# A change to a kernel

A Trainium2 kernel in raw Bass. Each change is traced through the code before it is run; then its result is given, and at the end why.

## The inputs

From the reference program:

~~~python
kernel_name = 'mk_flamingo_gated_d1_seqx_r4_4389c5'
~~~

The reference program's inputs, by name, type and shape:

~~~text
x: float32 [8, 256, 256]
ctx_1024: float32 [8, 256, 256]
mask_BxS2_bf1: bool [8, 256]
mask_BxSxS2_bf1: bool [8, 256, 256]
g_xattn: float32 [1]
g_ffn: float32 [1]
L0_xattn_Wq: float32 [256, 256]
L0_xattn_Wk: float32 [256, 256]
L0_xattn_Wv: float32 [256, 256]
L0_xattn_Wo: float32 [256, 256]
L0_xattn_bo: float32 [256]
L0_ffn_clip_x: float32 [1]
L0_ffn_clip_down: float32 [1]
L0_ffn_w_gate: float32 [704, 256]
L0_ffn_w_up: float32 [704, 256]
L0_ffn_w_down: float32 [256, 704]
~~~

## The kernel

This version passes the check below. Parts that the changes do not touch are left out, as marked.

~~~python
from contextlib import ExitStack
import concourse.bass as bass
from concourse import mybir
P = 128
ALU = mybir.AluOpType
ACT = mybir.ActivationFunctionType
AX = mybir.AxisListType
F32 = mybir.dt.float32
BF16 = mybir.dt.bfloat16
U8 = mybir.dt.uint8
I8 = mybir.dt.int8
MAGIC = 12582912.0
QMAX = 127.0
MASKED = 1e30
EPS = 1e-5
class Chain:
    def __init__(self, engine, sem):
        self.engine, self.sem, self.base, self.n = engine, sem, 0, 0
# ... lines 19 to 24 left out
    def step(self, instruction):
        self.then(instruction)
        self.wait()
    def loop(self, i, per_iteration):
        self.before = self.base + self.n
# ... lines 30 to 34 left out
def flamingo_block(nc, x, ctx_in, mask_rows, mask_full, g_xattn, g_ffn, Wq, Wk, Wv, Wo, bo,
                   clip_x, clip_down, w_gate, w_up, w_down, out):
    B, S, E = x.shape
    I = w_gate.shape[0]
    H = 16
    D = E // H
    EC = E // P
    QC = S // P
    NT = B * QC
    T = B * S
    IC = -(-I // P)
# ... lines 46 to 49 left out
    KR = 6 * D
    KM = KR + 2
    HH = H // 2
    NB = S // 32
    NCH = 4
    CW = T // NCH
    CT = CW // P
# ... lines 57 to 60 left out
    DVE_AT = {("row_max", 0): 3 * H + 12, ("turn", 1): H + 4, ("rec", 1): H + 5, ("back", 1): H + 9,
# ... lines 62 to 71 left out
    SCALE = float(D) ** -0.5
    assert E == 2 * P and S == 2 * P and D == 16 and CW == 512
# ... lines 74 to 77 left out
    with ExitStack() as stack:
        def sb(name, shape, dt=F32):
            return stack.enter_context(nc.sbuf_tensor(name, shape, dt))
        def pb(name, shape, dt=F32):
            return stack.enter_context(nc.psum_tensor(name, shape, dt))
        def sem(name):
            return stack.enter_context(nc.semaphore(name))
        x_rows = sb("x_rows", [P, NT, E])
        w_t = sb("w_t", [P, 4, EC, E])
        v_all = sb("v_all", [P, NT, E])
# ... lines 88 to 97 left out
        ident_f = sb("ident_f", [P, P])
        ident_b = sb("ident_b", [P, P], BF16)
        ones_f = sb("ones_f", [P, P])
        tg_bo = sb("tg_bo", [P, E])
        wd_scale = sb("wd_scale", [P, E])
# ... lines 103 to 105 left out
        max_parts = sb("max_parts", [HH, 2, 2, S], BF16)
        rec = sb("rec", [P, 2, NB])
        stats1 = sb("stats1", [P, 2, QC, 6])
        mv1 = sb("mv1", [P, 2, QC, 2])
# ... lines 110 to 120 stand in the diff
        mask_all = sb("mask_all", [P, 1])
        full_rows = sb("full_rows", [P, 1], mybir.dt.int32)
        pad_u8 = sb("pad_u8", [NT, P], U8)
# ... lines 124 to 129 left out
        w_scale = sb("w_scale", [P, 2 * IC + EC])
        w_inv = sb("w_inv", [P, 2 * IC + EC])
        w_scale_x = sb("w_scale_x", [P, 2 * IC])
# ... lines 133 to 136 left out
        k_st = big[:, words:2 * words].bitcast(BF16).rearrange("p (a h s) -> p a h s", a=2, h=H)
# ... lines 138 to 153 left out
        turned = part(2 * S, True).rearrange("p (g j r) -> p g j r", g=2, j=NB)
        att = part(S).rearrange("p (j g d) -> p j g d", j=NB, g=2)
        att_t = part(2 * EC * S).rearrange("p (a c s) -> p a c s", a=2, c=EC)
# ... lines 157 to 162 stand in the diff
        up_scaled = part(CW)
        h_int = wgu_rows[:].rearrange("p g c e -> p (g c e)").bitcast(I8).rearrange(
            "p (b c t) -> p b c t", b=B, c=IC)
# ... lines 166 to 168 left out
        bank_a = pb("bank_a", [P, 3, 512])
        bank_b = pb("bank_b", [P, 4, 512])
        bank_o = pb("bank_o", [P, 512])
        bank_m = bank_a[:, 2]
        spare = (bank_o, bank_m)
# ... lines 174 to 181 left out
        idents, consts, ones_rows = sem("idents"), sem("consts"), sem("ones_rows")
# ... lines 183 to 187 left out
        stats_done, rstd_done, xn_ready = sem("stats_done"), sem("rstd_done"), sem("xn_ready")
# ... lines 189 to 196 left out
        diag_ready, diag_done, wd_scale_ready = sem("diag_ready"), sem("diag_done"), sem("wd_scale_ready")
# ... lines 198 to 201 left out
        pv_done, turn_done = sem("pv_done"), sem("turn_done")
# ... lines 203 to 205 left out
        out_scaled_done = sem("out_scaled_done")
        means_done, hat_done = sem("means_done"), sem("hat_done")
        row_done = sem("row_done")
# ... lines 209 to 214 stand in the diff
        pad_zero, h_scale_ready = sem("pad_zero"), sem("h_scale_ready")
        h_int_ready, hq_ready = sem("h_int_ready"), sem("hq_ready")
        down_done, y_scaled, x2_stored = sem("down_done"), sem("y_scaled"), sem("x2_stored")
        out_last, summed, row_sum, stored_act = sem("out_last"), sem("summed"), sem("row_sum"), sem("stored_act")
        dve_chain, pool_chain = sem("dve_chain"), sem("pool_chain")
        G, CLIP, TG, EXPC, SIG = (scal[:, n:n + 2] for n in (0, 2, 4, 6, 8))
        AMAX, S_X, INV_X, HMAX, S_H, INV_H, OUT_S, PSUM_, PALL, TMP, TMP2 = (scal[:, n:n + 1] for n in range(10, 21))
        block = stack.enter_context(nc.Block())
        def tiles(b):
            return slice(QC * b, QC * b + QC) if isinstance(b, int) else bass.ds(b * QC, QC)
        def tile(t):
            return slice(t, t + 1) if isinstance(t, int) else bass.ds(t, 1)
# ... lines 227 to 230 left out
        def ring_bank(b, what):
            return bank_a[:, ring_of(b).index(what) % 3]
        def ring_free(b, what, known):
            ring = ring_of(b)
            i = ring.index(what)
            while True:
# ... lines 237 to 249 left out
                if before and before[0] == "out" and known >= (1, 2, 1)[before[1]]:
                    return out_scaled_done, QC * b + (-1, -2, 0)[before[1]]
# ... lines 252 to 268 left out
        def hats(n):
            return v_all[:, n * CT:(n + 1) * CT].rearrange("p t e -> p (t e)")
        def alone(engine):
            engine.sem_inc(carrier, 1)
        def pairs(engine, first, last, step):
            with engine.Fori(0, (last - first + 1) // 2) as i:
# ... lines 275 to 277 left out
        def _(sp):
# ... lines 279 to 305 left out
            def stack_load(b, p, quarter):
                h = slice(4 * quarter, 4 * quarter + 4)
# ... lines 308 to 311 left out
            def max_rows(b, p, half):
                sp.wait_ge(mp_done, 2 * b + half + 1)
                for k in range(2):
                    sp.dma_start(q_st[KR + k:KR + k + 1, p, HH * half:HH * half + HH],
                                 max_parts[:, half, k]).then_inc(max_in[half], 16)
            for b in range(B):
# ... lines 318 to 330 left out
                if 2 <= b <= 5:
                    first, half = divmod(b - 2, 2)
                    sp.wait_ge(parts_out[first], 32)
                    stack_load(first, first, 2 * half)
                    stack_load(first, first, 2 * half + 1)
            def step(b, p, i=None, ahead=True, after=True):
                max_rows(b, p, 1)
                if isinstance(b, int) and b < 2:
                    sp.wait_ge(parts_out[p], 16 + 16 * B // 2)
                for quarter in range(4):
                    if quarter == 2 and ahead:
                        max_rows(b + 1, 1 - p, 0)
                    if after:
                        sp.wait_ge(s_done, H * b + 4 * quarter + 4)
                        stack_load(b + 2, p, quarter)
# ... lines 346 to 350 left out
            sp.wait_ge(scale_ready, 1)
# ... lines 352 to 363 left out
        def _(pool):
            chain = Chain(pool, pool_chain)
            pool.memset(ident_f[:], 0.0).then_inc(idents, 1)
            pool.memset(ident_b[:], 0.0).then_inc(idents, 1)
            pool.wait_ge(idents, 2)
# ... lines 369 to 392 stand in the diff
            def lo_parts(b, p):
                for w in range(2):
                    pool.wait_ge(mid_done, 2 * b + w + 1)
                    pool.tensor_tensor(parts[:, p, w, LO[w]], resid[:, p, w], parts[:, p, w, MID[w]],
                                       ALU.subtract).then_inc(lo_done, 1)
# ... lines 398 to 404 stand in the diff
                chain.loop(i, 10)
                project(i * 2, 0)
                project(i * 2 + 1, 1)
# ... lines 408 to 410 left out
            for f in range(EC):
                for k in range(EC):
                    cols = slice(k * P, (k + 1) * P)
                    done = pool.tensor_copy(w_rows[:, 0, f, cols].rearrange("p (n g d) -> p n g d", n=4, g=2),
                                            w_rows[:, 3, f, cols].rearrange("p (g n d) -> p n g d", g=2, n=4))
            done.then_inc(wo_ordered, 1)
            def v_copy(b, p):
                alone(pool)
                pool.tensor_copy(v_cur[:, p, :, :, 0:D],
                                 v_all[:, tiles(b)].rearrange("p c (h d) -> p c h d", h=H)).then_inc(v_ready, 1)
            def max_split(b, half):
                pool.wait_ge(mf_done, 2 * b + half + 1)
                alone(pool)
                chain.step(pool.tensor_copy(max_parts[:, half, 0], max_f[:, half]))
                pool.tensor_tensor(max_parts[:, half, 1], max_f[:, half], max_parts[:, half, 0],
                                   ALU.subtract).then_inc(mp_done, 1)
            def second_rstd(b, p):
                pool.wait_ge(means_done, b + 1)
                alone(pool)
                rstd(newton[:, 2], mv2_now[:, p, :, 1], newton[:, 0], newton[:, 1], rs2[:, tiles(b)]).then_inc(rs2_ready, 1)
            def hat(b, p):
                pool.wait_ge(v_ready, b + 1)
                chain.step(pool.tensor_scalar(minus_mean[:, p], mv2_now[:, p, :, 0], -1.0, 0.0, ALU.mult, ALU.add))
                pool.wait_ge(rs2_ready, b + 2)
                for c in range(QC):
                    t = tile(b * QC + c)
                    done = pool.tensor_scalar(v_all[:, t].squeeze(1), x_rows[:, t].squeeze(1), minus_mean[:, p, c:c + 1],
                                              rs2[:, t], ALU.add, ALU.mult)
                done.then_inc(hat_done, 1)
            def residual(b, c):
                pool.wait_ge(x_res_ready, b + 1)
                pool.wait_ge(out_scaled_done, QC * b + c + 1)
                t = tile(b * QC + c)
                pool.tensor_tensor(x_rows[:, t].squeeze(1), x_rows[:, t].squeeze(1), out_scaled[:, c], ALU.add
                                   ).then_inc(x2_done, 1)
            def scale_heads(b, pair):
# ... lines 447 to 449 left out
                pool.tensor_tensor(att[:].rearrange("p j g d -> p g j d"), turned[:, :, :, 0:D],
                                   rec[:].unsqueeze(3).to_broadcast([P, 2, NB, D]), ALU.mult).then_inc(scaled_done, 1)
            def add_bias(b):
                pool.tensor_tensor(x_rows[:, tiles(b)], x_rows[:, tiles(b)],
                                   tg_bo[:].unsqueeze(1).to_broadcast([P, QC, E]), ALU.add
                                   ).then_inc(x_res_ready, 1)
            def step(b, p):
                if b:
                    pool.wait_ge(max_in[1], 32 * b)
                max_split(b, 1)
                if b >= 3:
                    hat(b - 3, 1 - p)
                if b:
                    scale_heads(b - 1, 1)
                    pool.wait_ge(pv_done, GROUPS * b)
                v_copy(b + 1, 1 - p)
                if b >= 2:
                    residual(b - 2, 1)
                add_bias(b)
                pool.wait_ge(max_in[0], 32 * (b + 1))
                max_split(b + 1, 0)
                if b:
                    residual(b - 1, 0)
                scale_heads(b, 0)
                if 2 <= b < B - 2:
                    second_rstd(b - 2, p)
# ... lines 476 to 483 left out
            pool.wait_ge(tg_ready, 1)
            pool.wait_ge(v_stored, B + 1)
            for b in range(B - 1):
# ... lines 487 to 505 stand in the diff
            pool.wait_ge(pad_zero, 2)
            def over_scale(n):
                pool.tensor_scalar(x_int[:, n].rearrange("p t e -> p (t e)"), hats(n), INV_X, 0.0, ALU.mult, ALU.add
# ... lines 509 to 515 stand in the diff
                for m, c in enumerate(POOL_CHUNKS):
                    pool.wait_ge(silu_done, n * IC + c + 4)
                    pool.wait_ge(up_copied, 2 * n + m + 2)
                    pool.tensor_tensor(h_all[:, c, n * CW:(n + 1) * CW], up_scaled[:], silu[:, 1], ALU.mult
                                       ).then_inc(pool_h_done, 1)
            pool.wait_ge(x2_stored, 16 * ONTO)
            for b in range(ONTO):
                pool.wait_ge(y_scaled, b + 5)
                pool.dma_start(out_dram[:, tiles(b)], v_all[:, tiles(b)], accum_op=ALU.add).then_inc(summed, 16)
            for b in range(ONTO, B - 1):
                pool.wait_ge(y_scaled, b + 5)
                pool.tensor_tensor(x_rows[:, tiles(b)], x_rows[:, tiles(b)], v_all[:, tiles(b)], ALU.add
                                   ).then_inc(row_sum, 1)
        @block.scalar
        def _(act):
# ... lines 531 to 535 left out
            def weight_copy(n):
                act.wait_ge(w_tr, n + 1)
                src = spare[n % 2][:].rearrange("p (c f) -> p c f", c=EC)
                if n < 2:
                    for c in range(EC):
                        done = act.activation(w_t[:, n, c].rearrange("p (d h) -> p d h", d=D),
                                              src[:, c].rearrange("p (h d) -> p d h", d=D), ACT.Copy)
                else:
                    done = act.activation(w_t[:, n], src, ACT.Copy)
                done.then_inc(w_ready, 1)
            def xt_copy(b, p):
                act.wait_ge(xt_done, b + 1)
                act.activation(xn_t[:, p], bank_b[:, p], ACT.Copy).then_inc(xn_t_ready, 1)
            def project(b, p, j, ahead=True, pieces=(0, 0, 0), middle=None, first=None):
                for w, done in enumerate((q_done, k_done)):
# ... lines 551 to 553 left out
                    act.activation(parts[:, p, w, HI[w]], bank_a[:, w], ACT.Copy).then_inc(hi_done, 1)
# ... lines 555 to 560 left out
                for w in range(2):
                    act.wait_ge(res_done, 2 * b + w + 3)
                    act.activation(parts[:, p, w, MID[w]], resid[:, p, w], ACT.Copy).then_inc(mid_done, 1)
                    if w == 0:
                        act.wait_ge(v_done, b + 1)
                        act.activation(v_all[:, tiles(b)], bank_o[:].rearrange("p (c e) -> p c e", c=QC), ACT.Copy
# ... lines 567 to 577 left out
            def max_copy(b, half, start=False):
                act.wait_ge(mt_done, 2 * b + half + 1)
                if not start:
                    act.wait_ge(mp_done, 2 * b + half - 1)
                src = bank_m if start and not half else ring_bank(b - 1 + half, "max_tr" if half else "next_max_tr")
                act.activation(max_f[:, half], src[0:HH, 0:S], ACT.Copy).then_inc(mf_done, 1)
# ... lines 584 to 586 left out
            def round_weights(first, last):
                if last > first:
                    act.wait_ge(w_scaled, 1)
                for rows, whole, n, r in weight_pieces[first:last]:
                    act.activation(whole, rows, ACT.Copy, scale=w_inv[0:r, n:n + 1]).then_inc(w_rounded, 1)
            def widen_weights(whole, to, rounded):
                act.wait_ge(w_rounded, rounded)
                act.activation(to, whole, ACT.Copy).then_inc(w_whole, 1)
# ... lines 595 to 609 left out
            def mask_biases(b):
                act.wait_ge(mask_in, 16)
                t = bass.ds(b * (2 * QC), 2 * QC)
                act.activation(mask_bias[:, t], mask_u8[:, t], ACT.Identity, scale=MASKED, bias=minus_masked[:]
# ... lines 614 to 619 left out
            act.activation(EXPC, CLIP, ACT.Exp, scale=-1.0).then_inc(tanhs, 1)
# ... lines 621 to 626 left out
            def exp(b, h):
# ... lines 628 to 630 left out
                act.activation(probabilities(h), ring_bank(b, ("exp", h)).rearrange("p (c s) -> p c s", c=QC), ACT.Exp,
                               scale=SCALE).then_inc(exp_done, 1)
            def scaled_out(b, c, bank):
# ... lines 634 to 637 left out
                act.activation(out_scaled[:, c], bank[:, 0:E], ACT.Copy, scale=gate_x[:, t:t + 1]
                               ).then_inc(out_scaled_done, 1)
            def ffn_weights(n):
                act.wait_ge(wq_tr, n + 1)
                bank = bank_b[:, n % 2].bitcast(BF16)
                if n < 9:
                    c = 2 * (n - 6)
                    w = 2 if n < 8 else 1
                    act.activation(wd_t[:, c:c + w], bank[:, 0:w * E].rearrange("p (c e) -> p c e", c=w),
                                   ACT.Copy).then_inc(wq_ready, 1)
                else:
                    act.activation(wd_t[0:ILAST, IC - 1], bank[0:ILAST, 0:E], ACT.Copy).then_inc(wq_ready, 1)
# ... lines 650 to 656 left out
            def step(b, p, ahead=True):
                if b == 0:
                    act.wait_ge(parts_out[0], 16 + 16 * B // 2)
                for h in range(H):
                    exp(b, h)
                    for what, of, _ in at_head(ACT_AT if ahead else ACT_LAST, h, b, p, b, ahead):
                        other(what, b, of, b == 0)
                    weights_beside(b, h)
            for b in range(7):
                step(b, b % 2)
            step(7, 1, ahead=False)
# ... lines 668 to 673 stand in the diff
            for c in range(QC):
                t = (B - 1) * QC + c
# ... lines 676 to 688 stand in the diff
            def silus(n, copy=True):
                for c in range(IC):
                    u = n * IC + c
# ... lines 692 to 694 left out
                    act.activation(silu[0:r, c % 3], bank_b[0:r, c % 3], ACT.Silu,
                                   scale=w_scale_x[0:r, c:c + 1]).then_inc(silu_done, 1)
                    if c in POOL_CHUNKS:
                        act.wait_ge(up_done, u + 1)
                        act.activation(up_scaled[:], bank_a[:, 0], ACT.Copy, scale=w_scale_x[:, IC + c:IC + c + 1]
# ... lines 700 to 708 stand in the diff
            act.wait_ge(h_scale_ready, 1)
            act.activation(h_int[:, 0, :, P:S], h_all[:, :, P:S], ACT.Copy, scale=INV_H).then_inc(h_int_ready, 1)
            for b in range(1, B):
                act.activation(h_int[:, b], h_all[:, :, b * S:(b + 1) * S], ACT.Copy, scale=INV_H
# ... lines 713 to 717 left out
        def _(dve):
# ... lines 719 to 725 left out
            def stats(b, p, j):
                dve.wait_ge(x_in[p], j * 16 + 16)
                alone(dve)
                for c in range(QC):
                    chain.then(dve.bn_stats(stats1[:, p, c], x_rows[:, tile(b * QC + c)]))
                chain.wait()
                alone(dve)
# ... lines 733 to 738 stand in the diff
                    done = dve.tensor_scalar(xn[:, p, c], x_rows[:, tile(b * QC + c)].squeeze(1),
                                             mv1[:, p, c, 0:1], rs1[:, p, c:c + 1], ALU.subtract, ALU.mult)
                done.then_inc(xn_ready, 1)
# ... lines 742 to 744 left out
            def maxima(b, p, h, bank):
                dve.wait_ge(a_done, H * b + h + 1)
                dve.tensor_reduce(neg_max[:, p, :, h], bank.rearrange("p (c s) -> p c s", c=QC),
                                  axis=AX.X, op=ALU.max, negate=True).then_inc(max_done, 1)
            def residue(b, p, w):
                dve.wait_ge(hi_done, 2 * b + w + 1)
                dve.tensor_tensor(resid[:, p, w], bank_a[:, w], parts[:, p, w, HI[w]], ALU.subtract
# ... lines 752 to 761 left out
            def mask_sums(n):
                dve.wait_ge(mask_in, 16)
                t = bass.ds(n * (NT // 4), NT // 4)
                chain.then(dve.tensor_reduce(mask_sum[:, t], mask_u8[:, t], axis=AX.X, op=ALU.add))
            def weight_amax(g):
                dve.wait_ge(ffn_w_in, 80)
                chain.then(dve.tensor_reduce(w_amax[:, bass.ds(g * IC, IC - 1)], wgu_rows[:, tile(g), 0:IC - 1].squeeze(1),
                                             axis=AX.X, op=ALU.max, apply_absolute_value=True))
                chain.then(dve.tensor_reduce(w_amax[0:ILAST, bass.ds(g * IC + (IC - 1), 1)],
                                             wgu_rows[0:ILAST, tile(g), IC - 1].squeeze(1),
                                             axis=AX.X, op=ALU.max, apply_absolute_value=True))
# ... lines 773 to 778 stand in the diff
            normalise(1, 1)
            stats(2, 0, 1)
            residue(0, 0, 0)
# ... lines 782 to 795 left out
            dve.tensor_reduce(mask_all[:], mask_sum[:], axis=AX.X, op=ALU.min).then_inc(all_ready, 1)
# ... lines 797 to 801 left out
            dve.tensor_scalar(tg_bo[:], tg_bo[:], TG[:, 0:1], None, ALU.mult).then_inc(tg_ready, 1)
            chain.step(dve.tensor_scalar(EXPC, EXPC, 1.0, None, ALU.add))
            chain.then(dve.reciprocal(SIG, EXPC))
            chain.step(dve.reciprocal(poison[:], poison[:]))
            chain.step(dve.tensor_scalar(poison[:], poison[:], 0.0, None, ALU.mult))
            dve.tensor_reduce(PSUM_, poison[:], axis=AX.X, op=ALU.add).then_inc(poison_sum, 1)
            dve.tensor_scalar(gate_x[:], poison[:], TG[:, 0:1], None, ALU.add).then_inc(gate_ready, 1)
            chain.step(dve.tensor_reduce(w_amax[:, 2 * IC:], wd_rows[:], axis=AX.X, op=ALU.max, apply_absolute_value=True))
            chain.step(dve.tensor_scalar(w_scale[:], w_amax[:], 1.0 / QMAX, None, ALU.mult))
            dve.reciprocal(w_inv[:], w_scale[:]).then_inc(w_scaled, 1)
            project(5, 1, 2, st=False)
            def project_and_maxima(b, p, first):
                for w in range(2):
# ... lines 815 to 817 left out
                    dve.tensor_tensor(resid[:, p, w], bank_a[:, w], parts[:, p, w, HI[w]], ALU.subtract
# ... lines 819 to 823 left out
            def turn(b, pair, g=slice(0, 2)):
# ... lines 825 to 827 left out
                done = dve.transpose(turned[:, g].rearrange("p g j r -> p (g j r)"), bank_o[:, g.start * S:g.stop * S])
                done.then_inc(turn_done, 1)
            def reciprocals(b, pair, g=slice(0, 2), turns=1, own=False):
                dve.wait_ge(turn_done, 2 * b + pair + turns)
# ... lines 832 to 835 left out
            def scale_heads(g=slice(0, 2)):
                chain.wait()
                chain.then(dve.tensor_tensor(att[:, :, g].rearrange("p j g d -> p g j d"), turned[:, g, :, 0:D],
                                             rec[:, g].unsqueeze(3).to_broadcast([P, g.stop - g.start, NB, D]),
                                             ALU.mult))
# ... lines 841 to 848 left out
            def residual(b):
                dve.wait_ge(x_res_ready, b + 1)
                for c in range(QC):
                    t = b * QC + c
                    dve.wait_ge(wo_done, QC * b + c + 1)
                    dve.scalar_tensor_tensor(x_rows[:, t], bank_b[:, 2 + c, 0:E], gate_x[:, t:t + 1],
                                             x_rows[:, t], ALU.mult, ALU.add).then_inc(x2_done, 1)
# ... lines 856 to 859 left out
            def row_means(b, p):
                chain.wait()
                if not (isinstance(b, int) and b == 0):
                    dve.wait_ge(hat_done, b)
# ... lines 864 to 866 left out
                done.then_inc(means_done, 1)
            def row_maxima(b):
                dve.wait_ge(hat_done, b + 2)
                dve.tensor_reduce(row_max[:, tiles(b)], v_all[:, tiles(b)], axis=AX.X, op=ALU.max,
                                  apply_absolute_value=True).then_inc(row_done, 1)
            def last_row_maxima():
                dve.wait_ge(means_done, B)
                dve.wait_ge(v_ready, B)
                for c in range(QC):
                    chain.then(dve.tensor_scalar(v_all[:, (B - 1) * QC + c], x_rows[:, (B - 1) * QC + c],
                                                 mv2_now[:, 1, c, 0:1], None, ALU.subtract))
                chain.wait()
                dve.tensor_reduce(row_max[:, tiles(B - 1)], v_all[:, tiles(B - 1)], axis=AX.X, op=ALU.max, apply_absolute_value=True
                                  ).then_inc(row_done, 1)
# ... lines 881 to 887 left out
            def down_scales():
                for c in range(EC):
                    done = dve.tensor_scalar(wd_diag[:, c], ident_f[:], w_scale[:, 2 * IC + c:2 * IC + c + 1],
                                             None, ALU.mult)
                done.then_inc(diag_ready, 1)
            def other(what, b, p):
                if what[0] == "row_max":
# ... lines 895 to 905 left out
            def step(b, p, known=B):
                for h in range(H):
                    for what, of, q in at_head(DVE_AT, h, b, p, known):
                        other(what, of, q)
                    maxima(b + 1, 1 - p, h, bank_b[:, h % 4])
            def groups(b, pair, g=slice(0, 2), turns=1):
# ... lines 912 to 918 left out
            def last_step():
# ... lines 920 to 934 left out
                groups(B - 1, 1, slice(0, 1))
                row_maxima(B - 3)
                groups(B - 1, 1, slice(1, 2), 2)
                back(B - 1, 1, 1, own=True)
                row_maxima(B - 2)
                residual(B - 1)
                statistics(B - 1)
            for b in range(B - 1):
# ... lines 943 to 957 stand in the diff
            dve.reciprocal(INV_X, S_X).then_inc(scale_ready, 1)
            dve.wait_ge(scale_ready, 1)
            def whole_x(n, t=slice(0, CT)):
                dve.tensor_copy(xq_b[:, n, t], x_int[:, n, t]).then_inc(xq_ready, 1)
            def quantise_ahead():
# ... lines 963 to 973 stand in the diff
            up_banks = (bank_b[:, 3], bank_a[:, 0], bank_a[:, 1])
            def h_maximum(n, c):
                r, u = (P if c < IC - 1 else ILAST), n * IC + c
# ... lines 977 to 980 left out
                chain.then(dve.tensor_reduce(h_max[0:r, tile(u)], h_all[0:r, c, bass.ds(n * CW, CW)], axis=AX.X, op=ALU.max,
                                             apply_absolute_value=True))
            def products(n, first=False):
                for c, maxima_of in zip(DVE_CHUNKS, ((), (0,), (2, 1), (3,))):
# ... lines 985 to 987 left out
                    dve.scalar_tensor_tensor(h_all[0:r, c, bass.ds(n * CW, CW)], up_banks[c % 3][0:r],
                                             w_scale_x[0:r, IC + c:IC + c + 1], silu[0:r, c % 3],
                                             ALU.mult, ALU.mult).then_inc(h_done, 1)
# ... lines 991 to 1000 left out
            dve.tensor_reduce(TMP2, h_max[:], axis=AX.X, op=ALU.max).then_inc(amax_part, 1)
            dve.wait_ge(amax_spread, 2)
            chain.step(dve.tensor_reduce(HMAX, bank_m[:, 0:P], axis=AX.X, op=ALU.max))
            chain.step(dve.tensor_scalar(S_H, HMAX, SIG[:, 1:2], 1.0 / QMAX, ALU.mult, ALU.mult))
# ... lines 1005 to 1007 left out
            chain.step(dve.tensor_scalar(h_int[:, 0, :, 0:P], h_all[:, :, 0:P], INV_H, None, ALU.mult))
            dve.tensor_copy(hq[:, :, 0:P], h_int[:, 0, :, 0:P]).then_inc(hq_ready, 1)
            def whole(b):
                dve.wait_ge(h_int_ready, b + 1)
                t = slice(b * S + (P if b == 0 else 0), (b + 1) * S)
                dve.tensor_copy(hq[:, :, t], h_int[:, b, :, P if b == 0 else 0:S]).then_inc(hq_ready, 1)
            def scale_down(b):
                if b == 0:
                    chain.wait()
                dve.wait_ge(down_done, b + 1)
                dve.tensor_tensor(v_all[:, tiles(b)], bank_b[:, b % 4].rearrange("p (c e) -> p c e", c=QC),
                                  wd_scale[:].unsqueeze(1).to_broadcast([P, QC, E]), ALU.mult
# ... lines 1020 to 1025 stand in the diff
                if b >= 2:
                    scale_down(b - 2)
            scale_down(B - 2)
            for c in range(QC):
                t = (B - 1) * QC + c
                dve.wait_ge(down_done, B + c)
                chain.step(dve.tensor_tensor(v_all[:, t], (bank_b[:, 3, 0:E], bank_a[:, 0, 0:E])[c], wd_scale[:], ALU.mult))
                dve.tensor_tensor(x_rows[:, t], x_rows[:, t], v_all[:, t], ALU.add).then_inc(out_last, 1)
        @block.tensor
        def _(pe):
            mm, tr = nc.tensor.matmul, nc.tensor.transpose
            pe.wait_ge(idents, 4)
            def weight_tr(n):
# ... lines 1039 to 1043 left out
                for k in range(EC):
                    for f in range(EC):
                        done = tr(spare[n % 2][:, k * E + f * P:k * E + (f + 1) * P],
                                  rows[:, f, k * P:(k + 1) * P], ident_f[:])
                done.then_inc(w_tr, 1)
            def x_tr(b, p, j):
                pe.wait_ge(xn_ready, b + 1)
                for k in range(EC):
                    for c in range(QC):
                        done = tr(bank_b[:, p, k * S + c * P:k * S + (c + 1) * P],
                                  xn[:, p, c, k * P:(k + 1) * P], ident_f[:])
                done.then_inc(xt_done, 1)
                pe.wait_ge(c_in[p], 16 * j + 16)
                for k in range(EC):
                    for c in range(QC):
                        done = tr(bank_b[:, 2 + p, k * S + c * P:k * S + (c + 1) * P],
                                  ctx_rows[:, p, c, k * P:(k + 1) * P], ident_f[:])
                done.then_inc(ct_done, 1)
            def max_tr(b, p, half, to, used):
                if used:
                    pe.wait_ge(*used)
                pe.wait_ge(max_done, H * b + HH * (half + 1))
                for c in range(QC):
                    done = tr(to[0:HH, c * P:(c + 1) * P], neg_max[:, p, c, HH * half:HH * (half + 1)], ident_f[:])
                done.then_inc(mt_done, 1)
            def early_scores(h, masked):
# ... lines 1070 to 1078 left out
                for c in range(QC):
                    to = bank_b[:, h % 4, c * S:(c + 1) * S]
                    done = mm(to, q_st[0:KR, 0, h, c * P:(c + 1) * P], k_st[0:KR, 0, h], start=True, stop=not masked)
                    if masked:
                        done = mm(to, ident_b[:], mask_bias[:, c], start=False, stop=True)
                done.then_inc(a_done, 1)
            def project(b, p, j, ahead=True, between=None, first=None):
                for w, (src, ready, done) in enumerate(((xn_t, xn_t_ready, q_done), (ctx_t, ctx_t_ready, k_done))):
                    pe.wait_ge(ready, b + 1)
                    pe.wait_ge(res_done, 2 * b + w + 1)
                    for f in range(EC):
                        for k in range(EC):
                            last = mm(bank_a[:, w, f * S:(f + 1) * S], w_t[:, w, k, f * P:(f + 1) * P],
                                      src[:, p, k * S:(k + 1) * S], start=(k == 0), stop=(k == EC - 1))
                        if f == EC - 1:
                            last.then_inc(done, 1)
# ... lines 1095 to 1099 left out
                for c in range(QC):
                    for k in range(EC):
                        last = mm(bank_o[:, c * E:(c + 1) * E], ctx_t[:, p, k * S + c * P:k * S + (c + 1) * P],
                                  w_t[:, 2, k], start=(k == 0), stop=(k == EC - 1))
                    if c == QC - 1:
                        last.then_inc(v_done, 1)
# ... lines 1106 to 1138 left out
            def ffn_weights(n):
# ... lines 1140 to 1142 left out
                bank = bank_b[:, n % 2].bitcast(BF16)
# ... lines 1144 to 1163 left out
            def attend(masked):
                def scores_for_max(b, p, j, h):
# ... lines 1166 to 1168 left out
                    for c in range(QC):
                        to = bank_b[:, h % 4, c * S:(c + 1) * S]
# ... lines 1171 to 1175 left out
                def scores_for_exp(b, p, h, known):
# ... lines 1177 to 1181 left out
                    for k in range(QC):
                        to = ring_bank(b, ("exp", h))[:, k * S:(k + 1) * S]
# ... lines 1184 to 1190 left out
                def product_with_v(b, p, g, start=False):
# ... lines 1192 to 1194 left out
                    if g % 2 == 0 and not start:
                        pe.wait_ge(turn_done, 2 * b + g // 2)
                    for k in range(QC):
                        for n in range(4):
                            h = 4 * g + n
                            done = mm(bank_o[n * 2 * D:(n + 1) * 2 * D, g % 2 * S:(g % 2 + 1) * S], v_cur[:, p, k, h],
                                      probabilities(h)[:, k], start=(k == 0), stop=(k == QC - 1))
                    done.then_inc(pv_done, 1)
                def project_out(b, p, c, to, used):
# ... lines 1204 to 1206 left out
                    for f in range(EC):
                        done = mm(to[:, 0:E], att_t[:, p, f, c * P:(c + 1) * P], w_t[:, 3, f],
# ... lines 1209 to 1220 left out
                def step(b, p, j, known=2 * B, ahead=True, after=True):
                    for h in range(H):
                        scores_for_exp(b, p, h, known)
                        if h + AHEAD < H:
                            if ahead:
                                scores_for_max(b + 1, 1 - p, j + p, h + AHEAD)
                        elif after:
                            scores_for_max(b + 2, p, j + 1, h + AHEAD - H)
                        for what, of, q in at_head(PE_AT if ahead else PE_LAST, h, b, p, known, ahead):
                            other(what, b, p, of, q, known)
                            if not ahead and what == "max_tr":
                                ffn_weights(0)
                                ffn_weights(1)
                        if not ahead and h == H - 2:
                            product_with_v(b, p, 2)
                        if not ahead and h in (6, 9, 11, 12):
                            ffn_weights({6: 2, 9: 3, 11: 4, 12: 5}[h])
                project_and_scores(6, 0, 3, 0, masked)
                project_and_scores(7, 1, 3, HH, masked)
                pe.wait_ge(ones_rows, 1)
# ... lines 1241 to 1252 left out
                ffn_weights(7)
                pe.wait_ge(turn_done, 2 * B)
                product_with_v(7, 1, 3)
# ... lines 1256 to 1303 stand in the diff
                            alone(pe)
                            for k in range(EC):
                                cols = slice(half * 2 * P, (half + 1) * 2 * P)
                                last = mm(to[:, cols], wgu_t[:, g, k, 0:P], xq_t[:, k, cols],
                                          start=(k == 0), stop=(k == EC - 1))
# ... lines 1309 to 1315 stand in the diff
                                (bank_b[0:r, c % 3], (silu_done, u + 1), gate_done),
                                (up_banks[c % 3][0:r], up_free(n, c), up_done))):
                            pe.wait_ge(*free)
                            alone(pe)
                            for k in range(EC):
                                last = mm(to, wgu_t[:, g, k, c * P:c * P + r], xq_t[:, k, bass.ds(n * CW, CW)],
                                          start=(k == 0), stop=(k == EC - 1))
                            last.then_inc(done, 1)
# ... lines 1324 to 1330 left out
                pe.wait_ge(amax_part, 2)
                spread(bank_m[:, 0:P], TMP2).then_inc(amax_spread, 1)
                def down_tile(b, c, to):
                    pe.wait_ge(hq_ready, b + 2 if b else c + 1)
                    for f in range(IC):
                        last = mm(to, hq[:, f, bass.ds(b * S + c * P, P)], wd_t[:, f],
                                  start=(f == 0), stop=(f == IC - 1))
                    return last
                def down(b, bank):
                    pe.wait_ge(y_scaled, b + 1)
                    for c in range(QC):
                        last = down_tile(b, c, bank_b[:, bank, c * E:(c + 1) * E])
                    last.then_inc(down_done, 1)
# ... lines 1344 to 1348 left out
                down_tile(B - 1, 1, bank_a[:, 0, 0:E]).then_inc(down_done, 1)
# ... lines 1350 to 1377 left out
~~~

## The check

Each version is built for the chip and then run in the instruction-level simulator with its race detector on. The run must end, and the outputs must be finite and agree with the reference within bounds. A version can fail by a data race, a semaphore race, a deadlock, NaN or inf, wrong values, a read of memory that it has not written, or a refusal by the build. The simulator fills memory that was never written with NaN and refuses most reads of bytes that still belong to an earlier tile. The race detector takes semaphore waits and drains, with what follows from them, as order. Queue order serves between TensorE's matmuls and transposes, except in the row-tile case below; on another engine it does not order a compute instruction's write after an earlier compute instruction's read, whatever the distance. It also counts as data races, when nothing orders them, two engines on one PSUM bank and 32-partition quadrant, reads included; two matmuls from different row tiles of one tiling mode into one bank and quadrant; and two Pool instructions in which different Q7 cores both read or both write the same 16 partitions, the cores being counted from each operand's start partition. A wait on an engine's compute instruction covers its earlier compute instructions. Most reads of SBUF or PSUM bytes last written under another tensor's name are refused, padding included.

## Change 1, to the kernel above

~~~diff
--- before.py
+++ after.py
@@ -110,11 +110,12 @@
         rs1 = sb("rs1", [P, 2, QC])
         newton = sb("newton", [P, 3, QC])
         minus_mean = sb("minus_mean", [P, 2, QC])
-        minus_half = sb("minus_half", [P, 2, QC])
-        newton_two = sb("newton_two", [P, 3, 2, QC])
+        minus_half = sb("minus_half", [P, QC])
         stats2 = sb("stats2", [P, QC, 6])
         mv2_now = sb("mv2_now", [P, 2, QC, 2])
         rs2 = sb("rs2", [P, NT])
+        rough = sb("rough", [P, 4, QC])
+        hat_t = sb("hat_t", [P, EC, CW])
         row_max = sb("row_max", [P, NT])
         scal = sb("scal", [P, 24])
         mask_sum = sb("mask_sum", [P, NT])
@@ -157,6 +158,7 @@
         out_scaled = part(QC * E).rearrange("p (c e) -> p c e", c=QC)
         p_second = part(HH * QC * S).rearrange("p (h c s) -> p h c s", h=HH, c=QC)
         x_int = part(NCH * CT * E // 4, True).bitcast(I8).rearrange("p (a t e) -> p a t e", a=NCH, t=CT)
+        first_int = x_int[:, 0].rearrange("p t e -> p (t e)").rearrange("p (k t) -> p k t", k=EC)
         xq_b = part(NCH * CT * E // 2).bitcast(BF16).rearrange("p (a t e) -> p a t e", a=NCH, t=CT)
         xq_t = part(EC * T // 2).bitcast(BF16).rearrange("p (c t) -> p c t", c=EC)
         silu = part(3 * CW).rearrange("p (a t) -> p a t", a=3)
@@ -209,6 +211,7 @@
         rs2_ready, amax_part, amax_spread, scale_ready = (
             sem("rs2_ready"), sem("amax_part"), sem("amax_spread"), sem("scale_ready"))
         poison_sum, x_over_scale, last_hat = sem("poison_sum"), sem("x_over_scale"), sem("last_hat")
+        rough_done, hat_tr, hat_t_ready, xq_first = sem("rough_done"), sem("hat_tr"), sem("hat_t_ready"), sem("xq_first")
         xq_ready, xq_tr, xq_t_ready = sem("xq_ready"), sem("xq_tr"), sem("xq_t_ready")
         pool_h_done, up_copied, pool_x = sem("pool_h_done"), sem("up_copied"), sem("pool_x")
         gate_done, up_done, silu_done, h_done = sem("gate_done"), sem("up_done"), sem("silu_done"), sem("h_done")
@@ -369,24 +372,25 @@
             for m in (ident_f, ident_b):
                 pool.affine_select(out=m[:], in_=m[:], compare_op=ALU.not_equal, fill=1.0, base=0,
                                    pattern=[[-1, P]], channel_multiplier=1).then_inc(idents, 1)
-            chain.step(pool.memset(minus_half[:].rearrange("p a c -> p (a c)"), -0.5))
+            chain.step(pool.memset(minus_half[:], -0.5))
             pool.sem_inc(rs2_ready, 1)
             pool.sem_inc(hat_done, 1)
             pool.memset(wd_t[ILAST:P, IC - 1], 0.0).then_inc(pad_zero, 1)
             pool.wait_ge(pad_zero, 1)
-            pool.memset(k_st[KR:KM].rearrange("r a h s -> r (a h s)").bitcast(mybir.dt.uint32), 0x3F803F80
-                        ).then_inc(ones_rows, 1)
-            pool.wait_ge(ones_rows, 1)
-            def rstd(y, var, v, t, out, half=minus_half[:, 0]):
+            def rstd(y, var, v, t, out):
                 alone(pool)
                 chain.step(pool.tensor_scalar(v, var, EPS, None, ALU.add))
-                chain.step(pool.tensor_tensor(y, v, half, ALU.pow))
+                chain.step(pool.tensor_tensor(y, v, minus_half[:], ALU.pow))
                 chain.step(pool.tensor_tensor(t, v, y, ALU.mult))
                 chain.step(pool.tensor_tensor(v, t, y, ALU.mult))
                 alone(pool)
                 chain.step(pool.tensor_scalar(t, v, -0.5, 1.5, ALU.mult, ALU.add))
                 alone(pool)
                 return pool.tensor_tensor(out, y, t, ALU.mult)
+            def rough_root(var):
+                alone(pool)
+                chain.step(pool.tensor_scalar(rough[:, 0], var, EPS, None, ALU.add))
+                pool.tensor_tensor(rough[:, 1], rough[:, 0], minus_half[:], ALU.pow).then_inc(rough_done, 1)
             def project_rstd(b, p, i=None):
                 pool.wait_ge(stats_done, b + 1)
                 rstd(rs1[:, p], mv1[:, p, :, 1], newton[:, 0], newton[:, 1], rs1[:, p]).then_inc(rstd_done, 1)
@@ -398,7 +402,13 @@
             def project(b, p, i=None):
                 project_rstd(b + 3, 1 - p)
                 lo_parts(b, p)
-            for b in range(3):
+            pool.wait_ge(stats_done, 1)
+            rough_root(mv1[:, 0, :, 1])
+            pool.wait_ge(rough_done, 1)
+            pool.memset(k_st[KR:KM].rearrange("r a h s -> r (a h s)").bitcast(mybir.dt.uint32), 0x3F803F80
+                        ).then_inc(ones_rows, 1)
+            pool.wait_ge(ones_rows, 1)
+            for b in range(1, 3):
                 project_rstd(b, b % 2)
             pool.wait_ge(rstd_done, 3)
             with pool.Fori(0, 2) as i:
@@ -487,19 +497,18 @@
                 step(b, b % 2)
             pool.wait_ge(max_in[1], 32 * (B - 1))
             max_split(B - 1, 1)
+            add_bias(B - 1)
             residual(B - 3, 1)
-            add_bias(B - 1)
+            second_rstd(B - 4, 0)
             residual(B - 2, 0)
             residual(B - 2, 1)
-            pool.wait_ge(means_done, B - 2)
-            alone(pool)
-            rstd(newton_two[:, 2], mv2_now[:, :, :, 1], newton_two[:, 0], newton_two[:, 1],
-                 rs2[:, QC * (B - 4):QC * (B - 2)].rearrange("p (a c) -> p a c", a=2), minus_half[:]).then_inc(rs2_ready, 2)
             hat(B - 4, 0)
+            second_rstd(B - 3, 1)
             hat(B - 3, 1)
             second_rstd(B - 2, 0)
             hat(B - 2, 0)
-            second_rstd(B - 1, 1)
+            pool.wait_ge(means_done, B)
+            rough_root(mv2_now[:, 1, :, 1])
             pool.wait_ge(rs2_ready, B + 1)
             pool.wait_ge(pv_done, GROUPS * B)
             pool.memset(h_all[ILAST:P, IC - 1], 0.0).then_inc(pad_zero, 1)
@@ -509,7 +518,6 @@
                                    ).then_inc(pool_x, 1)
             pool.wait_ge(scale_ready, 1)
             pool.wait_ge(last_hat, 1)
-            pool.wait_ge(xq_ready, 2)
             over_scale(2)
             over_scale(3)
             for n in range(NCH):
@@ -668,6 +676,11 @@
             act.wait_ge(gate_ready, 1)
             for n in range(6, 10):
                 ffn_weights(n)
+            act.wait_ge(diag_done, 1)
+            act.activation(wd_scale[:], bank_o[:, 0:E], ACT.Copy).then_inc(wd_scale_ready, 1)
+            for f in range(EC):
+                act.wait_ge(hat_tr, f + 1)
+                act.activation(hat_t[:, f], bank_a[:, f], ACT.Copy).then_inc(hat_t_ready, 1)
             act.activation(scal[:, 21:22], magic[:], ACT.Silu)
             act.wait_ge(rs2_ready, B + 1)
             act.wait_ge(row_done, B)
@@ -676,13 +689,8 @@
                 done = act.activation(v_all[:, t], v_all[:, t], ACT.Copy, scale=rs2[:, t:t + 1])
             done.then_inc(last_hat, 1)
             act.wait_ge(scale_ready, 1)
-            def first_xq_copy(half):
-                act.wait_ge(xq_tr, half + 1)
-                cols = slice(half * 2 * P, (half + 1) * 2 * P)
-                act.activation(xq_t[:, :, cols], spare[half][:].bitcast(BF16).rearrange("p (k t) -> p k t", k=EC)[:, :, cols],
-                               ACT.Copy).then_inc(xq_t_ready, 1)
             def xq_copy(n):
-                act.wait_ge(xq_tr, n + 2)
+                act.wait_ge(xq_tr, n)
                 act.activation(xq_t[:, :, bass.ds(n * CW, CW)],
                                bank_m[:].bitcast(BF16).rearrange("p (k t) -> p k t", k=EC), ACT.Copy
                                ).then_inc(xq_t_ready, 1)
@@ -700,9 +708,10 @@
                                        ).then_inc(up_copied, 1)
                     if c == 3 and copy:
                         xq_copy(n + 1)
-            act.activation(x_int[:, 0, 2:4], v_all[:, 2:4], ACT.Copy, scale=INV_X).then_inc(x_over_scale, 1)
-            first_xq_copy(0)
-            first_xq_copy(1)
+            act.wait_ge(hat_t_ready, EC)
+            act.activation(first_int[:, :, 2 * P:], hat_t[:, :, 2 * P:], ACT.Copy, scale=INV_X).then_inc(x_over_scale, 1)
+            act.wait_ge(x_over_scale, 1)
+            act.activation(xq_t[:, :, 2 * P:CW], first_int[:, :, 2 * P:], ACT.Copy).then_inc(xq_t_ready, 1)
             with act.Fori(0, NCH - 1) as n:
                 silus(n)
             silus(3, copy=False)
@@ -733,6 +742,11 @@
                 for c in range(QC):
                     done = dve.bn_aggr(mv1[:, p, c], stats1[:, p, c])
                 done.then_inc(stats_done, 1)
+            def root(n, out, done):
+                dve.wait_ge(rough_done, n)
+                chain.step(dve.scalar_tensor_tensor(rough[:, 2], rough[:, 1], -0.5, rough[:, 0], ALU.mult, ALU.mult))
+                chain.step(dve.scalar_tensor_tensor(rough[:, 3], rough[:, 2], 1.0, rough[:, 1], ALU.mult, ALU.mult))
+                dve.scalar_tensor_tensor(out, rough[:, 3], 1.5, rough[:, 1], ALU.add, ALU.mult).then_inc(done, 1)
             def normalise(b, p):
                 dve.wait_ge(rstd_done, b + 1)
                 for c in range(QC):
@@ -773,6 +787,7 @@
             chain.step(dve.memset(w_amax[:], 1.0))
             chain.then(dve.memset(h_max[:], 0.0))
             stats(0, 0, 0)
+            root(1, rs1[:, 0], rstd_done)
             normalise(0, 0)
             stats(1, 1, 0)
             ctx_copy(0, 0)
@@ -943,15 +958,15 @@
                 step(b, b % 2, b)
             last_step()
             last_row_maxima()
+            last = slice((B - 1) * QC, B * QC)
+            root(2, rs2[:, last], rs2_ready)
+            dve.wait_ge(rs2_ready, B + 1)
+            dve.wait_ge(row_done, B)
+            chain.step(dve.tensor_tensor(row_max[:, last], row_max[:, last], rs2[:, last], ALU.mult))
+            dve.tensor_reduce(TMP, row_max[:], axis=AX.X, op=ALU.max).then_inc(amax_part, 1)
             dve.wait_ge(diag_done, 1)
             chain.step(dve.tensor_reduce(PALL, bank_o[:, E:E + P], axis=AX.X, op=ALU.add))
             chain.then(dve.tensor_tensor(SIG[:, 0:1], SIG[:, 0:1], PALL, ALU.add))
-            dve.tensor_copy(wd_scale[:], bank_o[:, 0:E]).then_inc(wd_scale_ready, 1)
-            dve.wait_ge(rs2_ready, B + 1)
-            dve.wait_ge(row_done, B)
-            last = slice((B - 1) * QC, B * QC)
-            chain.step(dve.tensor_tensor(row_max[:, last], row_max[:, last], rs2[:, last], ALU.mult))
-            dve.tensor_reduce(TMP, row_max[:], axis=AX.X, op=ALU.max).then_inc(amax_part, 1)
             dve.wait_ge(amax_spread, 1)
             chain.step(dve.tensor_reduce(AMAX, bank_m[:, 0:P], axis=AX.X, op=ALU.max))
             chain.step(dve.tensor_scalar(S_X, AMAX, SIG[:, 0:1], 1.0 / QMAX, ALU.mult, ALU.mult))
@@ -963,11 +978,10 @@
                 for n in (2, 3):
                     dve.wait_ge(pool_x, n - 1)
                     whole_x(n)
-            chain.step(dve.tensor_scalar(x_int[:, 0, 0:2], v_all[:, 0:2], INV_X, None, ALU.mult))
-            whole_x(0, slice(0, 2))
+            dve.wait_ge(hat_t_ready, EC)
+            chain.step(dve.tensor_scalar(first_int[:, :, 0:2 * P], hat_t[:, :, 0:2 * P], INV_X, None, ALU.mult))
+            dve.tensor_copy(xq_t[:, :, 0:2 * P], first_int[:, :, 0:2 * P]).then_inc(xq_first, 1)
             chain.step(dve.tensor_scalar(w_scale_x[:], w_scale[:, 0:2 * IC], S_X, None, ALU.mult))
-            dve.wait_ge(x_over_scale, 1)
-            whole_x(0, slice(2, 4))
             chain.step(dve.tensor_scalar(x_int[:, 1].rearrange("p t e -> p (t e)"), hats(1), INV_X, None, ALU.mult))
             whole_x(1)
             dve.wait_ge(pad_zero, 2)
@@ -1020,6 +1034,7 @@
                                   ).then_inc(y_scaled, 1)
             whole(0)
             chain.step(dve.tensor_scalar(OUT_S, S_H, TG[:, 1:2], None, ALU.mult))
+            dve.wait_ge(wd_scale_ready, 1)
             chain.then(dve.tensor_scalar(wd_scale[:], wd_scale[:], OUT_S, None, ALU.mult))
             for b in range(1, B):
                 whole(b)
@@ -1256,48 +1271,48 @@
                 ffn_weights(8)
                 for f in range(EC):
                     pe.wait_ge(at_done, 2 * B - 1 + f)
+                    if f:
+                        pe.wait_ge(hat_done, 3)
+                        pe.wait_ge(out_scaled_done, QC * (B - 1))
                     for c in range(QC):
                         done = mm(bank_b[:, 2 + c, 0:E], att_t[:, 1, f, c * P:(c + 1) * P], w_t[:, 3, f],
                                   start=(f == 0), stop=(f == EC - 1))
                         if f == EC - 1:
                             done.then_inc(wo_done, 1)
+                    if f == 0:
+                        weight_scales()
                 ffn_weights(9)
                 feed_forward()
-            def feed_forward():
-                def spread(to, column):
-                    return tr(to, column.to_broadcast([P, P]), ident_f[:])
+            def spread(to, column):
+                return tr(to, column.to_broadcast([P, P]), ident_f[:])
+            def weight_scales():
+                pe.wait_ge(turn_done, 2 * B + 1)
                 pe.wait_ge(diag_ready, 1)
                 pe.wait_ge(poison_sum, 1)
                 mm(bank_o[:, 0:E], ones_f[:], wd_diag[:].rearrange("p c e -> p (c e)"), start=True, stop=True)
                 spread(bank_o[:, E:E + P], PSUM_).then_inc(diag_done, 1)
+            def feed_forward():
+                for f in range(EC):
+                    for t in range(CT):
+                        done = tr(bank_a[:, f, t * P:(t + 1) * P], v_all[:, t, f * P:(f + 1) * P], ident_f[:])
+                    done.then_inc(hat_tr, 1)
                 pe.wait_ge(wq_ready_dve, 6)
                 pe.wait_ge(wq_ready, 4)
                 pe.wait_ge(x2_done, QC * B)
                 pe.wait_ge(amax_part, 1)
                 spread(bank_m[:, 0:P], TMP).then_inc(amax_spread, 1)
-                pe.wait_ge(wd_scale_ready, 1)
                 def xq_transpose(n):
-                    pe.wait_ge(xq_ready, n + 2)
+                    pe.wait_ge(xq_ready, n)
                     bank = bank_m[:].bitcast(BF16)
                     for k in range(EC):
                         for t in range(CT):
                             done = tr(bank[:, k * CW + t * P:k * CW + (t + 1) * P], xq_b[:, n, t, k * P:(k + 1) * P],
                                       ident_b[:])
                     done.then_inc(xq_tr, 1)
-                def first_xq_transpose(half):
-                    pe.wait_ge(xq_ready, half + 1)
-                    bank = spare[half][:].bitcast(BF16)
-                    for k in range(EC):
-                        for t in range(2 * half, 2 * half + 2):
-                            done = tr(bank[:, k * CW + t * P:k * CW + (t + 1) * P], xq_b[:, 0, t, k * P:(k + 1) * P],
-                                      ident_b[:])
-                    done.then_inc(xq_tr, 1)
-                first_xq_transpose(0)
-                first_xq_transpose(1)
                 up_banks = (bank_b[:, 3], bank_a[:, 0], bank_a[:, 1])
                 def first_product():
                     for half in range(2):
-                        pe.wait_ge(xq_t_ready, half + 1)
+                        pe.wait_ge(*((xq_first, 1), (xq_t_ready, 1))[half])
                         for g, (to, free, done) in enumerate(((bank_b[:, 0], (silu_done, 1), gate_done),
                                                               (up_banks[0], product_free(0, 0), up_done))):
                             pe.wait_ge(*free)
@@ -1309,7 +1324,7 @@
                             if half == 1:
                                 last.then_inc(done, 1)
                 def gate_up(n, first=0, ahead=True):
-                    pe.wait_ge(xq_t_ready, n + 2)
+                    pe.wait_ge(xq_t_ready, n + 1)
                     for c in range(first, IC):
                         r, u = (P if c < IC - 1 else ILAST), n * IC + c
                         for g, (to, free, done) in enumerate((
~~~

### Trace

1. Hunks in order.
- Buffers: `minus_half` shrinks to [P, QC], `newton_two` goes, and `rough` [P,4,QC] and `hat_t` [P,EC,CW] (4 KiB per partition) arrive. `first_int` is a view of `x_int[:, 0]`.
- Semaphores: `rough_done`, `hat_tr`, `hat_t_ready`, `xq_first`.
- Pool start: `rough_root` for block 0; the ones memset moves after it; `range(3)` becomes `range(1, 3)`.
- Pool tail: `add_bias` moves up, the double rstd is split, and the last root is halved with DVE. The wait on `xq_ready` 2 goes.
- Act: copies `wd_scale` from `bank_o`, copies `bank_a` to `hat_t`, and makes half of chunk 0; `first_xq_copy` goes.
- DVE: `root`, a reordered tail, the other half of chunk 0, and a later wait on `wd_scale_ready`.
- PE: `weight_scales` sits between f=0 and f=1 of the last output product, hat transposes go to `bank_a`, and the first xq transposes and the `wd_scale_ready` wait go.

2. First root. Does DVE compute the same value? Pool leaves v = var+EPS in `rough[:, 0]` and y = v^-0.5 in `rough[:, 1]`. DVE forms -0.5·y·v, then that times y, then (that + 1.5)·y. This is the old Newton step. Each intermediate goes through `chain.step`, and the first read follows `dve.wait_ge(rough_done, n)`.

3. `rstd_done` now has two incrementing engines. Could Pool's b=1 increment meet the wait meant for DVE's? `project_rstd(1, 1)` waits `stats_done` 2. DVE posts that in `stats(1, 1, 0)`, queued after `root(1, ...)` and `normalise(0, 0)`. A wait on that instruction covers both, so the order is DVE 1, Pool 2, Pool 3. Pool's rewrite of `rs1[:, 0]` for b=2 waits `stats_done` 3, which follows the read in `normalise(0, 0)`.

4. `rs2_ready`, with B=8. The initial increment gives 1, steps b=2..5 bring it to 5, and blocks 4, 5, 6 bring it to 8. DVE's `root(2, rs2[:, last], rs2_ready)` gives 9 = B+1. DVE waits `rough_done` 2, and Pool posts that after `hat(6)`, so 8 is reached first. Pool rewrites `rough` after `means_done` 8, which lies after DVE's first root. `hat(4)`, `hat(5)` and `hat(6)` wait 6, 7 and 8, which the split rstds supply in order.

5. Pool tail deadlock? `second_rstd(4)` waits `means_done` 5, which needs the residuals of block 4. Those are (4,0) in step 5 and (4,1) in step 6, both before it. The place of `row_means(4)` in DVE's list is in left-out lines; nothing printed shows it needing `residual(6, ...)`.

6. `weight_scales` on PE. It waits `turn_done` 2·8+1 = 17, `diag_ready` and `poison_sum`, before f=1 issues. Could DVE need f=1 first? In `last_step`, the second turn (17) belongs to `groups(B - 1, 1, slice(1, 2), 2)`, before `residual(B - 1)`, which is what needs `wo_done`. No `down_scales` call appears in the printed tail or after `last_step()`, so it lies earlier. No cycle appears. All turns have read `bank_o` by 17, and the open sums in `bank_b` 2 and 3 are in other banks, so the start flag of the `bank_o` matmul does not touch them.

7. `bank_a` for the hat transposes. Are the last Act reads finished? `out_scaled_done` 14 covers block 6's outputs. `product_with_v(7, 1, 3)` reads the last probabilities, so it must follow their exps; its wait line is left out. `hat_done` 3 means `hat(0)` and `hat(1)` are done, which is v_all tiles 0..3, exactly chunk 0. Act copies bank f after `hat_tr` f+1. `first_product` reuses the bank only after `xq_first`, which follows `hat_t_ready` 2.

8. Readers of `bank_o` after `diag_done`. Formerly DVE read both parts: `PALL` from columns E:E+P and `wd_scale` from 0:E. Now Act runs `act.wait_ge(diag_done, 1)` and `act.activation(wd_scale[:], bank_o[:, 0:E], ACT.Copy)`, while DVE runs `dve.wait_ge(diag_done, 1)` and `chain.step(dve.tensor_reduce(PALL, bank_o[:, E:E + P], ...))`. `bank_o` is [P, 512] fp32, one 2 KiB bank, and both reads cover all 128 partitions. The Trainium skill's PSUM page says two engines may not touch one bank and quadrant together, two reads at disjoint columns included. What orders the two reads?

9. Act before DVE? Act's completion shows only through `wd_scale_ready`, `hat_t_ready` and later increments. DVE waits `wd_scale_ready` only before scaling by `OUT_S`, and `hat_t_ready` only after `scale_ready`. Both come after the PALL reduce. DVE's waits before PALL are `wo_done`, `means_done`, `v_ready`, `rough_done` 2, `rs2_ready`, `row_done` and `diag_done`. `rough_done` 2 comes from Pool, whose own wait is `means_done`. `wo_done` comes from PE before `ffn_weights(9)`, and Act's copy follows its own `ffn_weights(9)`, which waits `wq_tr` 10. So no printed path leads from the copy back to DVE.

10. DVE before Act? Ahead of the copy, Act waits `gate_ready`, `wq_tr` 7..10 and `diag_done`. PALL posts only DVE's chain semaphore. The next DVE increment others see is `scale_ready`, which Act waits for after the copy. `amax_part` sits on the reduce before PALL, and PE waits on it after `ffn_weights(9)` anyway. Neither direction is ordered. Likely spacing in time does not help, since only semaphore waits and drains count as order.

11. Remaining counts. `whole_x(1..3)` give `xq_ready` 1..3, matching `xq_transpose(n)`. `xq_tr` n matches `xq_copy(n)`. `xq_t_ready` is 1 after Act's half, then n+1 for `gate_up(n)`. Both halves of `xq_t` for chunk 0 are written before `first_product` reads them. `wd_scale` is written by Act and waited for before DVE's in-place multiply.

12. Weighing. Arithmetic, counts and visible deadlock paths hold. The new Act read of `bank_o` beside DVE's PALL read has no ordering edge, on any schedule. The forecast is a data race of the PSUM bank kind.

Verdict before the run: it fails with a data race (chance of passing: 13 in 100).

### Result

The version failed with a data race.

~~~text
PsumBankConflict: PSUM bank conflict (core 0): DVE READ(bank_o) and the earlier Activation READ(bank_o) both use PSUM bank 7, partitions 0-31, and nothing orders them: the earlier instruction is Activation instruction #250 and engine DVE is only synchronized with Activation instructions through #246.
Prior Instruction I-1588 : ACT Activation wait:S[diag_done]>=1 out=[dt.float32@wd_scale_set:[[256, 128], [1, 256]]] in=[dt.float32@bank_o_set:[[512, 128], [1, 256]], 0, 1, 0] func=ActivationFunctionType.Copy  update:S[wd_scale_ready]++1
Current Instruction I-2427 : DVE TensorReduce wait:S[diag_done]>=1 out=[dt.float32@scal_set+18:[[24, 128], [1, 1]]] in=[dt.float32@bank_o_set+256:[[512, 128], [1, 128]]] op=AluOpType.add axis=AxisListType.X  update:S[dve_chain]++1
~~~

## Trying a fix

Steps 8 to 10 found this: Activation #250 is the `wd_scale` copy, DVE's read the `PALL` reduce, both in bank 7, and DVE knows Activation only through #246. Waiting for `wd_scale_ready` before `PALL` orders them; step 9 shows that the copy needs nothing after it.

~~~diff
--- before.py
+++ after.py
@@ -966,4 +966,5 @@
             dve.tensor_reduce(TMP, row_max[:], axis=AX.X, op=ALU.max).then_inc(amax_part, 1)
             dve.wait_ge(diag_done, 1)
+            dve.wait_ge(wd_scale_ready, 1)
             chain.step(dve.tensor_reduce(PALL, bank_o[:, E:E + P], axis=AX.X, op=ALU.add))
             chain.then(dve.tensor_tensor(SIG[:, 0:1], SIG[:, 0:1], PALL, ALU.add))
~~~

The copy itself increments `wd_scale_ready`, so its read is complete before DVE reads `bank_o`. The count stays 1, and the later wait is merely repeated. The new wait adds a deadlock risk, but the copy needs only earlier DVE work and PE's `ffn_weights(9)`. A second race in the new chunk 0 path, over aliased buffers with left-out layouts, could still have been hidden by the first. Chance of passing: 85 in 100.

The patched version failed with a data race.

~~~text
RaceCondition: Single-core race (core 0)
READ(w_scale_x) without proper synchronization with prior op WRITE(w_scale_x) which is DVE instruction #350, but this READ is only synchronized with DVE instructions through #349.
Prior Instruction I-2442 : DVE TensorScalarPtr out=[dt.float32@w_scale_x_set:[[12, 128], [1, 12]]] in=[dt.float32@w_scale_set:[[14, 128], [1, 12]], dt.float32@scal_set+11:[[24, 128], [1, 1]]] op0=AluOpType.mult reverse0=False op1=AluOpType.bypass reverse1=False apply_transpose=False is_tensor_scalar_addr=False is_scalar_tensor_tensor=False is_tensor_tensor_scan=False negate_second_output=False  update:S[dve_chain]++1
[cut]
~~~

### A second try, on top of the first

The bank conflict is gone, and a race that it hid now shows. DVE #350 writes `w_scale_x`, and the reader is synchronized with DVE only through #349. The reader's line is cut. It is likely Act's first `ACT.Silu`, whose scale is `w_scale_x`. The old code wrote `w_scale_x` before the second half's `xq_ready`, which PE awaited. The change puts `xq_first` on the `tensor_copy` into `xq_t`, just ahead of that write. PE's `first_product` waits for `xq_first` and Act for `gate_done`, so neither learns of the write. A repair has to put the write before an increment that PE already awaits. It needs only `S_X` and `w_scale`, so it can go before the `hat_t_ready` wait. That covers Act's `up_scaled` read and the DVE products as well.

~~~diff
--- before.py
+++ after.py
@@ -980,8 +980,8 @@
                     dve.wait_ge(pool_x, n - 1)
                     whole_x(n)
+            chain.step(dve.tensor_scalar(w_scale_x[:], w_scale[:, 0:2 * IC], S_X, None, ALU.mult))
             dve.wait_ge(hat_t_ready, EC)
             chain.step(dve.tensor_scalar(first_int[:, :, 0:2 * P], hat_t[:, :, 0:2 * P], INV_X, None, ALU.mult))
             dve.tensor_copy(xq_t[:, :, 0:2 * P], first_int[:, :, 0:2 * P]).then_inc(xq_first, 1)
-            chain.step(dve.tensor_scalar(w_scale_x[:], w_scale[:, 0:2 * IC], S_X, None, ALU.mult))
             chain.step(dve.tensor_scalar(x_int[:, 1].rearrange("p t e -> p (t e)"), hats(1), INV_X, None, ALU.mult))
             whole_x(1)
~~~

DVE now completes `w_scale_x` before it issues the copy that increments `xq_first`, so PE's wait covers the write and `gate_done` and `up_done` carry it to Act. The number of chain steps is unchanged, and `S_X` is complete before the moved line. No new wait can deadlock. What remains is a possible third fault later in the feed-forward part, where several buffers share left-out space; that is the smaller risk. Chance of passing: 86 in 100.

The patched version passed the check.

The pass confirms both orders for the check; it was not run on a chip. The patch cures both. `PALL` now waits for Act's copy, DVE's half of chunk 0 comes after the `w_scale_x` write, and the wait before `OUT_S` is redundant.

"step 9 shows" should name step 10, which lists the copy's waits. "has to put the write" is too strong: another Act wait would do. The reader was guessed, since its line is cut from the message, and its `gate_done` wait stands in left-out lines.

## Why change 1 failed

The PSUM rule goes by bank and quadrant, reads included. The check and the Trainium skill's PSUM page both state it. Before the change DVE made both of these reads of `bank_o`, so this pair had no second engine.

For `w_scale_x` the rule is that a wait on an engine's compute instruction covers that instruction and the engine's earlier compute instructions, not later ones. The old write came before the second half's `xq_ready`.

On a chip, ScalarE and VectorE reads of one bank and quadrant that overlap raise `PSUM_COLLISION`, mostly with wrong data, as the page reports. This kernel on a chip: not run.

The trace in hindsight. The first forecast before any fix was right, by the reported pair. Steps 8 to 10 decided it.

Step 9 is false where "DVE's waits before PALL are" gives a closed list: `last_step` also prints `row_maxima(B - 2)`, which waits `hat_done`, and `residual(B - 1)`, which waits `x_res_ready`. Both come from Pool and do not add the missing edge.

Step 7 is false where it says that `first_product` reuses the bank: `first_product` writes `bank_b[:, 0]` and `up_banks[0]`, which is `bank_b[:, 3]`. `bank_a` is written by `gate_up`, which waits for `xq_t_ready`, and Act posts that after `hat_t_ready` 2.

Steps 5, 6 and 7 leaned partly on left-out lines. The patched version's pass settles their deadlock and `bank_a` doubts for the check.

The trace missed the second race, on `w_scale_x`. Step 11 checked the counts and the two halves of `xq_t`, but not the scale that DVE wrote after posting `xq_first`.

To carry over. When one of two reads of a PSUM bank and quadrant moves to another engine, look for an order by semaphore waits or drains between the reads even at disjoint columns; a shared wait on the producer orders neither. When a release is posted earlier, list the later writes that it used to cover.
